# Per-image reuse of the value-magnitude record, with one range check per image and layer

A Trainium2 kernel in Tile, reviewed for correctness before it was run.

## The reference

~~~python
import numpy as np
import jax
import jax.numpy as jnp
def _softmax(x, axis=-1):
    return jax.nn.softmax(x, axis=axis)
def _gelu(x):
    return jax.nn.gelu(x, approximate=True)
def _silu(x):
    return jax.nn.silu(x)
def _sigmoid(x):
    return jax.nn.sigmoid(x)
def _layernorm(x, axis=-1, eps=1e-5):
    m = jnp.mean(x, axis=axis, keepdims=True)
    v = jnp.var(x, axis=axis, keepdims=True)
    return (x - m) / jnp.sqrt(v + eps)
def _scatter_add(tgt, idx, src, axis=0):
    return tgt.at[idx].add(src)
def _segment_sum(src, seg, n):
    return jax.ops.segment_sum(src, seg, n)
kernel_name = 'mk_conv_seq_d2_conv_nhwc256_a2aab9'
def setup_inputs(seed: int = 0):
    np.random.seed(seed)
    _w = jnp.asarray
    def _rec_inputs():
        import jax
        import jax.numpy as jnp
        _gk = jax.random.key(seed)
        x = -0.0002928 + 1 * jax.random.normal(jax.random.fold_in(_gk, 1), (4, 64, 64, 256), jnp.float32)
        return x
    x = _rec_inputs()
    def _L0_conv_setup():
        import jax, jax.numpy as jnp
        import numpy as np
        C = 256
        CQK = C // 8
        key = jax.random.key(seed)
        ks = jax.random.split(key, 8)
        B, H, W = (4, 64, 64)
        inputs = jax.random.normal(ks[0], (B, H, W, C), dtype=jnp.float32)
        s = 1.0 / np.sqrt(C)
        Wq = jax.random.normal(ks[1], (C, CQK), dtype=jnp.float32) * s
        bq = jnp.zeros((CQK,), dtype=jnp.float32)
        Wk = jax.random.normal(ks[2], (C, CQK), dtype=jnp.float32) * s
        bk = jnp.zeros((CQK,), dtype=jnp.float32)
        Wv = jax.random.normal(ks[3], (C, C), dtype=jnp.float32) * s
        bv = jnp.zeros((C,), dtype=jnp.float32)
        gamma = jnp.float32(0.7)
        return {'inputs': inputs, 'Wq': Wq, 'bq': bq, 'Wk': Wk, 'bk': bk, 'Wv': Wv, 'bv': bv, 'gamma': gamma}
    _L0_conv_all = _L0_conv_setup()
    _L0_conv_in = {k: v for k, v in _L0_conv_all.items() if k in ('Wq', 'bq', 'Wk', 'bk', 'Wv', 'bv', 'gamma', )}
    del _L0_conv_all
    def _L1_conv_setup():
        import jax, jax.numpy as jnp
        import numpy as np
        B, H, W, C = (4, 64, 64, 256)
        CQK, CV = (C // 8, C // 2)
        key = jax.random.key(seed)
        ks = jax.random.split(key, 5)
        s = lambda cin: 1.0 / np.sqrt(cin)
        return {'x': jax.random.normal(ks[0], (B, H, W, C), jnp.float32), 'Wf': jax.random.normal(ks[1], (C, CQK), jnp.float32) * s(C), 'bf': jnp.zeros((CQK,), jnp.float32), 'Wg': jax.random.normal(ks[2], (C, CQK), jnp.float32) * s(C), 'bg': jnp.zeros((CQK,), jnp.float32), 'Wh': jax.random.normal(ks[3], (C, CV), jnp.float32) * s(C), 'bh': jnp.zeros((CV,), jnp.float32), 'Wo': jax.random.normal(ks[4], (CV, C), jnp.float32) * s(CV), 'bo': jnp.zeros((C,), jnp.float32)}
    _L1_conv_all = _L1_conv_setup()
    _L1_conv_in = {k: v for k, v in _L1_conv_all.items() if k in ('Wf', 'bf', 'Wg', 'bg', 'Wh', 'bh', 'Wo', 'bo', )}
    del _L1_conv_all
    return {
        "x": x,
        "L0_conv_Wq": _L0_conv_in["Wq"],
        "L0_conv_bq": _L0_conv_in["bq"],
        "L0_conv_Wk": _L0_conv_in["Wk"],
        "L0_conv_bk": _L0_conv_in["bk"],
        "L0_conv_Wv": _L0_conv_in["Wv"],
        "L0_conv_bv": _L0_conv_in["bv"],
        "L0_conv_gamma": _L0_conv_in["gamma"],
        "L1_conv_Wf": _L1_conv_in["Wf"],
        "L1_conv_bf": _L1_conv_in["bf"],
        "L1_conv_Wg": _L1_conv_in["Wg"],
        "L1_conv_bg": _L1_conv_in["bg"],
        "L1_conv_Wh": _L1_conv_in["Wh"],
        "L1_conv_bh": _L1_conv_in["bh"],
        "L1_conv_Wo": _L1_conv_in["Wo"],
        "L1_conv_bo": _L1_conv_in["bo"],
    }
def reference(x, L0_conv_Wq, L0_conv_bq, L0_conv_Wk, L0_conv_bk, L0_conv_Wv, L0_conv_bv, L0_conv_gamma, L1_conv_Wf, L1_conv_bf, L1_conv_Wg, L1_conv_bg, L1_conv_Wh, L1_conv_bh, L1_conv_Wo, L1_conv_bo):
    import jax
    import jax.numpy as jnp
    def _L0_conv_ref(inputs, Wq, bq, Wk, bk, Wv, bv, gamma):
        import jax, jax.numpy as jnp
        import numpy as np
        C = 256
        CQK = C // 8
        B, H, W, Cin = inputs.shape
        N = H * W
        x = inputs.reshape(B, N, Cin)
        q = x @ Wq + bq
        k = x @ Wk + bk
        v = x @ Wv + bv
        energy = jnp.einsum('bnd,bmd->bnm', q, k)
        attn = jax.nn.softmax(energy, axis=-1)
        x_out = jnp.einsum('bnm,bmc->bnc', attn, v)
        out = gamma * x_out.reshape(B, H, W, Cin) + inputs
        return out
    def _L1_conv_ref(x, Wf, bf, Wg, bg, Wh, bh, Wo, bo):
        import jax, jax.numpy as jnp
        import numpy as np
        B, H, W, C = (4, 64, 64, 256)
        CQK, CV = (C // 8, C // 2)
        b, h, w, c = x.shape
        hw = h * w
        xt = x.reshape(b, hw, c)
        f = xt @ Wf + bf
        g = xt @ Wg + bg
        v = xt @ Wh + bh
        s = jnp.einsum('bqd,bkd->bqk', g, f)
        beta = jax.nn.softmax(s, axis=-1)
        o = jnp.einsum('bqk,bkd->bqd', beta, v)
        o = o @ Wo + bo
        return x + o.reshape(b, h, w, c)
    def _gn(v, G=32, eps=1e-5):
        B_, H_, W_, C_ = v.shape
        g = v.reshape(B_, H_, W_, G, C_ // G)
        m = jnp.mean(g, axis=(1, 2, 4), keepdims=True)
        s = jnp.var(g, axis=(1, 2, 4), keepdims=True)
        return ((g - m) / jnp.sqrt(s + eps)).reshape(v.shape)
    def _ln_c(v, eps=1e-6):
        m = jnp.mean(v, axis=-1, keepdims=True)
        s = jnp.var(v, axis=-1, keepdims=True)
        return (v - m) / jnp.sqrt(s + eps)
    def _ln_t(v, eps=1e-5):
        m = jnp.mean(v, axis=-1, keepdims=True)
        s = jnp.var(v, axis=-1, keepdims=True)
        return (v - m) / jnp.sqrt(s + eps)
    def _to_tokens(v):
        B_, H_, W_, C_ = v.shape
        return v.reshape(B_, H_ * W_, C_)
    def _from_tokens(t, like):
        return t.reshape(like.shape)
    x = _L0_conv_ref(x, L0_conv_Wq, L0_conv_bq, L0_conv_Wk, L0_conv_bk, L0_conv_Wv, L0_conv_bv, L0_conv_gamma)
    x = _L1_conv_ref(x, L1_conv_Wf, L1_conv_bf, L1_conv_Wg, L1_conv_bg, L1_conv_Wh, L1_conv_bh, L1_conv_Wo, L1_conv_bo)
    return x
~~~

## The kernel before

This version passed the check below.

Parts that the change does not touch are left out, as marked.

~~~python
from contextlib import ExitStack
import concourse.bass as bass
import concourse.tile as tile
from concourse import mybir
from concourse.masks import make_identity
from concourse._compat import with_exitstack
F32 = mybir.dt.float32
F32R = mybir.dt.float32r
I32 = mybir.dt.int32
AF = mybir.ActivationFunctionType
ALU = mybir.AluOpType
AX = mybir.AxisListType
P = 128
QB = 512
QB0 = 256
NT = QB // P
S = 32
DOWN = 2.0**-13
EPS = 2.0**-12
UP = 2.0**12
AHEAD = 3
OUT_AT = "5a 6b 11a 12b 13b 14b"
FIRST_OUT_AT = "2a 3a 5a 5b 5b 6b"
LATE_OUT_AT = "9b 10b 12b"
MOVED_AT = 1
KEEP, AHEAD_OF = 3, 1.0
Q_AHEAD = 6
VALUES_FROM = {7: 7 * 16 + 5, 6: 6 * 16 + 9}
VALUES_AT = [(0, ())] + [(2 * j - 2, (3, 7)) for j in range(1, 6)] + [(10, (1, 5, 9)), (13, (1, 5, 9))]
WIDE = 8
MANUAL_FROM = 8
SEEN_FROM, SEEN_EVERY = 17, 6
SPLIT1 = (0, 2, 4, 6, 8, 10, 12, 14)
MOVED_LAST = (2, 3, 4, 5, 6, 7, 8)
WHOLE_LAST = (12, 14)
MOVED_IMAGE = (2, 3, 5, 6, 8, 9, 11, 12)
MOVED_SUMS = (3, 5, 7, 9, 11, 14)
SUM_MIN, SUM_MAX, VALUE_MAX, GAMMA_MAX = 2.0**-64, 2.0**96, 2.0**16, 2.0**14
def general_path(tc, x, w0, w1, wo, bo, gamma, out):
    nc = tc.nc
    B, N, C = x.shape
    NCC, NB, NI = C // P, N // QB, N // (2 * P)
    D = w0[0].shape[1]
    CV = (w0[4].shape[1], w1[4].shape[1])
    with ExitStack() as ctx:
        const = ctx.enter_context(tc.tile_pool(name="g_const", bufs=1))
        data = ctx.enter_context(tc.tile_pool(name="g_data", bufs=1))
        work = ctx.enter_context(tc.tile_pool(name="g_work", bufs=2))
        ps_st = ctx.enter_context(tc.tile_pool(name="g_ps_st", bufs=2, space=bass.MemoryType.PSUM))
        ps_acc = ctx.enter_context(tc.tile_pool(name="g_ps_acc", bufs=1, space=bass.MemoryType.PSUM))
        ps_side = ctx.enter_context(tc.tile_pool(name="g_ps_side", bufs=2, space=bass.MemoryType.PSUM))
        ident = const.tile([P, P], F32, name="g_ident")
        make_identity(nc, ident)
        ones = const.tile([P, P], F32, name="g_ones")
        nc.vector.memset(ones, 1.0)
        sel = const.tile([P, P], F32, name="g_sel")
# ... lines 57 to 60 left out
        for l, (q_w, q_b, k_w, k_b, v_w, v_b) in enumerate((w0, w1)):
# ... lines 62 to 64 left out
            ):
                w_sb = const.tile([P, NCC, P], F32, name=f"g_w{what}{l}")
                nc.vector.memset(w_sb, 0.0)
                b_sb = const.tile([P, 1], F32, name=f"g_b{what}{l}")
# ... lines 69 to 75 left out
            v_sb = const.tile([P, NCC, CV[l]], F32, name=f"g_wv{l}")
            nc.sync.dma_start(v_sb, v_w.rearrange("(c p) d -> p c d", p=P))
            wv.append(v_sb)
            vb_sb = const.tile([P, CV[l]], F32, name=f"g_bv{l}")
            nc.sync.dma_start(vb_sb, v_b.partition_broadcast(P))
            bv.append(vb_sb)
        wo_sb = const.tile([P, C], F32, name="g_wo")
        nc.sync.dma_start(wo_sb, wo)
        bo_sb = const.tile([P, C], F32, name="g_bo")
        nc.sync.dma_start(bo_sb, bo.partition_broadcast(P))
        gamma_sb = const.tile([P, 1], F32, name="g_gamma")
        nc.sync.dma_start(gamma_sb, gamma.partition_broadcast(P))
        def side_psum(name):
            return ps_side.tile([P, QB], F32, tag="g_side", name=name)
        with tc.For_i(0, B, 1, name="g_images") as b:
            xT = []
            for j in range(NB):
                x_nat = work.tile([P, NT, C], F32, tag="g_x_nat", name=f"g_x_nat_{j}")
                src = x[bass.ds(b, 1), j * QB : (j + 1) * QB, :].rearrange("b (t p) c -> p (b t) c", p=P)
                nc.sync.dma_start(x_nat, src)
                xT.append(data.tile([P, NCC, QB], F32, tag="g_xT", bufs=NB, name=f"g_xT_{j}"))
# ... lines 97 to 101 left out
            for l in range(2):
                q_t, k_t, v_t = [], [], []
                for j in range(NB):
                    for dst, w_sb, b_sb, what in ((q_t, wq[l], bq[l], "q"), (k_t, wk[l], bk[l], "k")):
                        dst.append(data.tile([P, QB], F32, tag=f"g_{what}", bufs=NB, name=f"g_{what}_{l}_{j}"))
# ... lines 107 to 110 left out
                    v_t.append(data.tile([P, NT, CV[l]], F32, tag=f"g_v{l}", bufs=NB, name=f"g_v_{l}_{j}"))
# ... lines 112 to 119 left out
                for j in range(NB):
                    m8 = work.tile([P, NT, NB], F32, tag="g_m8", name=f"g_m8_{l}_{j}")
                    diag = work.tile([P, NT, P], F32, tag="g_diag", name=f"g_diag_{l}_{j}")
                    for t in range(NT):
                        for kb in range(NB):
# ... lines 125 to 128 left out
                            )
                            nc.vector.reduce_max(m8[:, t, kb : kb + 1], ps, axis=AX.X)
                        m = work.tile([P, 1], F32, tag="g_m", name=f"g_m_{l}_{j}_{t}")
                        nc.vector.reduce_max(m, m8[:, t, :], axis=AX.X)
                        nc.vector.tensor_scalar(diag[:, t, :], ident, m, None, ALU.mult)
                    ps = side_psum(f"g_psr_{l}_{j}")
                    nc.tensor.matmul(ps, sel, diag.rearrange("p t q -> p (t q)"), start=True, stop=True)
                    nc.vector.tensor_add(q_t[j], q_t[j], ps)
                    acc = ps_acc.tile([P, NCC, QB], F32, tag="g_acc", name=f"g_acc_{l}_{j}")
                    p_sum = work.tile([P, 2, QB], F32, tag="g_p_sum", name=f"g_p_sum_{l}_{j}")
                    for i in range(NI):
                        st = ps_st.tile([P, 2, QB], F32, tag="g_st", name=f"g_st_{l}_{j}_{i}")
# ... lines 141 to 147 left out
                        p = work.tile([P, 2, QB], F32, tag="g_p", name=f"g_p_{l}_{j}_{i}")
# ... lines 149 to 153 left out
                        for c in range(CV[l] // P):
                            for g in range(2):
                                kt = 2 * i + g
                                nc.tensor.matmul(
# ... lines 158 to 160 left out
                                    start=(kt == 0),
                                    stop=(kt == 2 * NI - 1),
                                )
                    ps = side_psum(f"g_pss_{l}_{j}")
                    for g in range(2):
                        nc.tensor.matmul(ps, ones, p_sum[:, g, :], start=(g == 0), stop=(g == 1))
                    r = work.tile([P, QB], F32, tag="g_r", name=f"g_r_{l}_{j}")
                    nc.vector.reciprocal(r, ps)
                    o_sb = work.tile([P, NCC, QB], F32, tag="g_o", name=f"g_o_{l}_{j}")
                    for c in range(CV[l] // P):
                        nc.vector.tensor_mul(o_sb[:, c, :], acc[:, c, :], r)
                    if l == 0:
                        nc.vector.tensor_scalar(o_sb, o_sb, gamma_sb, None, ALU.mult)
                        nc.vector.tensor_add(xT[j], xT[j], o_sb)
                        continue
                    y = work.tile([P, NT, C], F32, tag="g_y", name=f"g_y_{j}")
# ... lines 177 to 188 left out
def fast_path(ctx: ExitStack, tc: tile.TileContext, x, w0, w1, wo, bo, gamma, out, off):
    nc = tc.nc
    B, N, C = x.shape
    NCC = C // P
    NB = N // QB
    D = w0[0].shape[1]
    CV = (w0[4].shape[1], w1[4].shape[1])
    W = C + 2
    ROW = C + 4
    assert C == 2 * P and CV == (C, P) and D == 32 and N % QB == 0
    G = (4, 2)
    NQ = (N // QB0, N // QB)
    NI = (N // (G[0] * P), N // (G[1] * P))
    NS = QB0 // P
    NH = N // QB0
    split = [[l == 0 or i in SPLIT1 for i in range(NI[l])] for l in range(2)]
    V1 = NI[1] - sum(split[1])
    PER_LAYER = NQ[0] * NI[0]
    PER_IMAGE = 2 * PER_LAYER
    assert NQ[1] * NI[1] == PER_LAYER
    const = ctx.enter_context(tc.tile_pool(name="const", bufs=1))
    data = ctx.enter_context(tc.tile_pool(name="data", bufs=1))
    work = ctx.enter_context(tc.tile_pool(name="work", bufs=2))
    dram = ctx.enter_context(tc.tile_pool(name="dram", bufs=1, space=bass.MemoryType.DRAM))
    ps_main = ctx.enter_context(tc.tile_pool(name="ps_main", bufs=1, space=bass.MemoryType.PSUM))
    ps_side = ctx.enter_context(tc.tile_pool(name="ps_side", bufs=2, space=bass.MemoryType.PSUM))
    turned = {}
    def load_squares(key, tokens):
        t = work.tile([P, NCC, QB0], F32, tag="squares", bufs=2, name="squares_" + "_".join(map(str, key)))
        for c in range(NCC):
            for a in range(P // S):
                ch = c * P + a * S
                nc.sync.dma_start(
                    t[a * S : (a + 1) * S, c, :].rearrange("j (b i) -> j b i", i=S),
                    tokens[:, ch : ch + S].rearrange("(b j) i -> j b i", j=S),
                )
        turned[key] = t
    def load_half(b, h):
        if b < B and h < NH:
            load_squares((b, 0, h), x[b, h * QB0 : (h + 1) * QB0, :])
    rows = {}
    LEAD_BUFS = sum(split[1])
    LEAD = V1 // NS
    def load_first(h):
        if h < NH:
            tiles = []
            for n in range(h * NS, (h + 1) * NS):
                tiles.append(data.tile([P, C], F32, tag="v1", bufs=V1, name=f"x_nat_{n}"))
                nc.sync.dma_start(tiles[-1], x[0, n * P : (n + 1) * P, :])
            rows[0, 0, h] = (tiles, ident)
    ident = work.tile([P, NT, QB0], F32, tag="moved", bufs=1, name="ident")[:, 0, :P]
    for h in range(LEAD):
        load_first(h)
    make_identity(nc, ident)
    ident_dram = dram.tile([P, P], F32, name="ident_dram")
    nc.sync.dma_start(ident_dram, ident)
    ones = const.tile([P, 1], F32, name="ones")
    nc.vector.memset(ones, 1.0)
    quarters = const.tile([P, NT], F32, name="quarters")
    nc.vector.memset(quarters, 0.0)
    for t in range(NT):
        nc.vector.memset(quarters[t * S : (t + 1) * S, t : t + 1], 1.0)
    inverse = const.tile([P, 2, N // P], F32, name="inverse")
    seen_v = const.tile([P, 2, B * NH], F32, name="seen_v")
    down = const.tile([P, 1], F32, name="down")
    nc.vector.memset(down, -DOWN)
    nc.vector.memset(seen_v, 0.0)
    wqk, bqk, wv = [], [], []
    bv1 = const.tile([P, 1], F32, name="bv1")
    gamma_sb = const.tile([P, 1], F32, name="gamma")
    wo_sb = const.tile([P, C], F32, name="wo")
    for l, (q_w, q_b, k_w, k_b, v_w, v_b) in enumerate((w0, w1)):
        queue = (nc.scalar, nc.gpsimd)[l]
        w_sb = work.tile([P, NCC, 2 * D], F32, tag="small", bufs=4, name=f"wqk_whole{l}")
        b_sb = const.tile([P, 1], F32, name=f"bqk{l}")
        for g, w_dram, b_dram in ((0, q_w, q_b), (D, k_w, k_b)):
            queue.dma_start(w_sb[:, :, g : g + D], w_dram.rearrange("(c p) d -> p c d", p=P))
            queue.dma_start(b_sb[2 * D + g : 3 * D + g, :], b_dram.rearrange("(d o) -> d o", o=1))
        w_parts = const.tile([P, NCC, 4 * D], F32R, name=f"wqk{l}")
        high, low = w_parts[:, :, : 2 * D], w_parts[:, :, 2 * D :]
        nc.scalar.copy(high, w_sb)
        nc.vector.tensor_sub(low, w_sb, high.bitcast(F32))
        wqk.append(w_parts)
        bqk.append(b_sb)
        v_sb = const.tile([P, NCC, CV[l]], F32, name=f"wv{l}")
        queue.dma_start(v_sb, v_w.rearrange("(c p) d -> p c d", p=P))
        wv.append(v_sb)
    nc.gpsimd.dma_start(bv1, w1[5].rearrange("(c o) -> c o", o=1))
    nc.gpsimd.dma_start(wo_sb, wo)
    nc.gpsimd.dma_start(gamma_sb, gamma.partition_broadcast(P))
    def side_psum(name):
        return ps_side.tile([P, QB], F32, tag="side", name=name)
    v0 = []
    for j in range(NB):
        forms = {}
        for what, col in (("h", 1.0), ("l", 0.0), ("d", -EPS)):
            t = const.tile([P, NT, ROW], F32R, tag=f"v0{what}_{j}", name=f"v0{what}_{j}")
            nc.vector.memset(t[:, :, C : C + 1].bitcast(F32), col)
            nc.vector.memset(t[:, :, C + 1 : W].bitcast(F32), 0.0)
            forms[what] = t
        v0.append(forms)
    bias = dram.tile([2, C], F32, name="bias")
    def bias_unit():
        rows = work.tile([P, C], F32, tag="small", bufs=4, name="bias_v")
        nc.sync.dma_start(rows, w0[5].partition_broadcast(P))
        nc.vector.tensor_scalar(rows, rows, gamma_sb, None, ALU.mult)
        nc.sync.dma_start(bias[0:1, :], rows[0:1, :])
        wide_bias = work.tile([P, P], F32, tag="small", bufs=4, name="wide_bias")
        nc.vector.memset(wide_bias, 1.0)
        nc.vector.tensor_scalar(wide_bias, wide_bias, bv1, None, ALU.mult)
        ps = side_psum("ps_bias")[:, :C]
        nc.tensor.matmul(ps, wide_bias, wo_sb, start=True, stop=True)
        rows = work.tile([P, C], F32, tag="small", bufs=4, name="bias_o")
# ... lines 302 to 308 left out
    now = [-1]
    def put(n, slot, *stages):
        todo.setdefault((n, slot), []).extend(stages)
    def lead_psum(key, name, tag):
        if key < (0, 0, 2 * AHEAD):
            return ps_main.tile([P, QB], F32, tag=tag, name=name)
        return side_psum(name)
    def transpose_stages(b, l, h):
        key = (b, l, h)
        lead = b == l == 0 and h % 2 == 1
        def turn():
            tag = "v1_parts" if lead else "xT"
            xT[key] = data.tile([P, NCC, QB0], F32, tag=tag, bufs=LEAD_BUFS if lead else 1, name=f"xT_{b}_{l}_{h}")
# ... lines 322 to 332 left out
        def cut():
            x_parts[key] = [
                (data if lead else work).tile(
# ... lines 336 to 349 left out
    def qk_stages(b, l, h):
# ... lines 351 to 367 left out
        def take():
            t["parts"] = data.tile(
# ... lines 370 to 380 left out
            nc.scalar.copy(t["parts"][top, :], t["parts"][bottom, :].bitcast(F32))
        def rest():
            parts = t["parts"]
            nc.vector.tensor_sub(parts[bottom, :], parts[bottom, :].bitcast(F32), parts[top, :].bitcast(F32))
            if part == 0:
                qk_dram[b, l, j] = dram.tile([2, 2, D, QB], F32, name=f"qk_dram_{b}_{l}_{j}")
            nc.sync.dma_start(qk_dram[b, l, j].rearrange("h w d n -> (h w d) n")[:, cols], parts.bitcast(F32))
            if part == 1:
                stored[b, l, j] = now[0]
            if b == l == 0:
                near = parts.rearrange("(h w d) n -> h w d n", h=2, w=2)
                load_k(b, l, j, cols, near)
                if h == 0:
                    load_q(b, l, j, cols, near)
        return multiply, take, add, cut, rest
    def v_stages(b, l, h):
        key = (b, l, h)
        j, part = divmod(h, 2)
        t = {}
        cut_v = split[l][h if l == 1 else 0]
        def multiply():
            t["ps"] = ps = lead_psum(key, f"psv_{b}_{l}_{h}", "pair")[:, : NS * CV[l]].rearrange("p (t c) -> p t c", c=CV[l])
            for n in range(NS):
                for c in range(NCC):
                    nc.tensor.matmul(
                        ps[:, n, :],
                        xT[key][:, c, n * P : (n + 1) * P],
                        wv[l][:, c, :],
                        start=(c == 0),
                        stop=(c == NCC - 1),
                    )
        def look(high, seen):
            ps = side_psum(f"look_{b}_{h}").rearrange("p (t c) -> p t c", c=C)
            nc.scalar.activation(ps, high.bitcast(F32), AF.Abs, accum_out=seen)
        def take():
            ps = t["ps"]
            seen = seen_v[:, l, b * NH + h : b * NH + h + 1]
            if cut_v:
                if l == 0:
                    tiles = slice(part * NS, (part + 1) * NS)
                    t["forms"] = [v0[j][what][:, tiles, :C] for what in ("h", "l", "d")]
                else:
                    v = data.tile([P, 3 * NS, P], F32R, tag="v1_parts", bufs=sum(split[1]), name=f"v_{b}_{h}")
                    t["forms"] = [v[:, n * NS : (n + 1) * NS, :] for n in range(3)]
                    v_t[b, h] = dict(zip("hld", t["forms"]))
                if b == B - 1 and h in WHOLE_LAST and l == 1:
                    v_whole[h] = (
                        const.tile([P, G[1], P], F32, tag=kept_whole, name=f"v_whole_{h}")
                        if h == NH - 2
                        else work.tile([P, G[1], P], F32, tag="moved", bufs=1, name=f"v_whole_{h}")
                    )
                    nc.scalar.copy(v_whole[h], ps)
                nc.scalar.activation(t["forms"][0], ps, AF.Copy, scale=1.0 - DOWN)
                if b == l == 0:
                    put(SEEN_FROM + SEEN_EVERY * h, "b", lambda: look(t["forms"][0], seen))
                else:
                    nc.scalar.activation(t["forms"][1], ps, AF.Abs, accum_out=seen)
            else:
                v_t[b, h] = data.tile([P, G[1], P], F32, tag="v1", bufs=V1, name=f"v_{b}_{h}")
                nc.scalar.copy(v_t[b, h], ps)
                nc.scalar.activation(ps, ps, AF.Abs, accum_out=seen)
        def rest():
            if cut_v:
                high, low, d = t["forms"]
                nc.vector.scalar_tensor_tensor(d, high.bitcast(F32), -1.0 - EPS, t["ps"], ALU.mult, ALU.add)
                nc.vector.scalar_tensor_tensor(low, d.bitcast(F32), UP, high.bitcast(F32), ALU.mult, ALU.add)
        return multiply, take, rest
    def project_stages(b, l, h):
        return transpose_stages(b, l, h), qk_stages(b, l, h), v_stages(b, l, h)
    def load_rows(dst, parts, which, order):
        for n, h in enumerate(order):
            nc.gpsimd.dma_start(dst[n * D : (n + 1) * D, :], parts[h, which])
    def load_q(b, l, j, cols=slice(0, QB), parts=None):
        if (b, l, j) not in q_t:
            q_t[b, l, j] = data.tile([P, QB], F32R, tag="q", bufs=2, name=f"q_{b}_{l}_{j}")
        parts = qk_dram[b, l, j].bitcast(F32R) if parts is None else parts
        load_rows(q_t[b, l, j][:, cols], parts, 0, (0, 0, 1, 1))
    def load_k(b, l, j, cols=slice(0, QB), parts=None):
        if (b, l, j) not in k_t:
            k_t[b, l, j] = data.tile([P, QB], F32R, tag="k", bufs=NB, name=f"k_{b}_{l}_{j}")
        parts = qk_dram[b, l, j].bitcast(F32R) if parts is None else parts
        load_rows(k_t[b, l, j][:, cols], parts, 1, (0, 1, 0, 1))
    def nothing():
        pass
    moved_until, in_slot = [0.0, 0.0], {}
    last_block = B * PER_IMAGE - NI[1]
    free_at = {n: -1.0 for n in range(WIDE)}
    free_at.update({(j, what): -1.0 for j in (NB - 2, NB - 1) for what in "hld"})
# ... lines 469 to 471 left out
    def wide(name, until, dtype=F32):
        step = now[0] % PER_IMAGE - PER_LAYER
        until_step = until - (now[0] - now[0] % PER_IMAGE) - PER_LAYER
        def may_have(k):
            if isinstance(k, int):
                return True
            if isinstance(k, str):
                return step >= 0 and now[0] // PER_IMAGE == B - 1
            if dtype != F32R or step < 0:
                return False
            return now[0] // PER_IMAGE == B - 1 or until_step < VALUES_FROM[k[0]]
        which = min((k for k in free_at if may_have(k)), key=free_at.get)
        free_at[which] = until
        while any(held is not None and held == in_slot.get(which) for _, _, _, held in later_sums):
            later_sums.pop(0)[2]()
        in_slot[which] = name
        if isinstance(which, str):
            return const.tile([P, NT, QB0], dtype, tag=which, name=name)
        if not isinstance(which, int):
            return v0[which[0]][which[1]][:, :, :C]
        return work.tile([P, NT, QB0], dtype, tag=f"wide{which}", bufs=1, name=name)
    def small(name):
        return work.tile([P, C], F32, tag="small", bufs=4, name=name)
    class Step:
        def __init__(self, b, l, j, i):
            self.n = b * PER_IMAGE + l * PER_LAYER + j * NI[l] + i
            self.b, self.l, self.j, self.i = b, l, j, i
            self.first, self.last = i == 0, i == NI[l] - 1
            self.split = split[l][i]
            self.of_last = self.n >= last_block
            if self.of_last and i in WHOLE_LAST:
                self.split = False
# ... lines 504 to 506 left out
        def scores(self):
            b, l, j, i = self.b, self.l, self.j, self.i
            n = 2 * QB // G[l]
            q0 = j * n % QB
            index = j * NI[1] + i
            in_pair = index > 0 and index % 2 == 0 if l == 1 else b > 0 and j == i == 0
            tag = "pair" if in_pair else "st"
            st = ps_main.tile([P, G[l], n], F32, tag=tag, name=f"st_{self.key}")
# ... lines 515 to 534 left out
        def move_sum(self):
            b, j, i = self.b, self.j, self.i
            if self.l == 1 and i in self.moved:
                order, both = self.moved.index(i), 1 + self.late
                if order < both:
                    tag = accumulators[2 * (j % 2) + order] if self.late else "moved"
                    pool = const if self.late else work
                    moved_sums[b, j, order] = pool.tile(
                        [P, NT, QB0], F32, tag=tag, bufs=1, name=f"p_sum_moved_{b}_{j}_{order}"
# ... lines 544 to 549 left out
        def cut_low(self):
            if self.split:
                self.low = wide(f"low_{self.key}", self.n + 0.7, F32R)
                nc.vector.tensor_sub(self.low, self.p, self.high.bitcast(F32))
        def cut_both(self):
            if self.split:
                self.d = wide(f"d_{self.key}", self.n + (1.0 if self.l == 0 else 1.9), F32R)
                nc.vector.scalar_tensor_tensor(
                    self.d, self.low.bitcast(F32), -UP, self.high.bitcast(F32), ALU.mult, ALU.add
                )
        def add_up(self, p_sum):
            if self.l == 0 or self.i in self.moved:
                return
            kept = [i for i in range(NI[1]) if i not in self.moved]
            if self.i == kept[0]:
                first_p.append(self.p)
                return
            def issue():
                other = first_p.pop(0) if self.i == kept[1] else p_sum
                nc.vector.tensor_add(p_sum, other, self.p)
            later_sums.append((1.15, self.n + (KEEP if self.n < last_block else 0), issue, f"p_{self.key}"))
        def products_first(self, acc, s, what):
            p, v, which = {
                "h": (self.high, "h", 0), "l": (self.low, "l", 0), "d": (self.d, "d", 1)
            }[what]
            width = C if what == "l" and not self.last else W
            for g in range(G[0]):
# ... lines 577 to 582 left out
                )
        def products_second(self, acc, parts, halves=(slice(0, QB // QB0),), between=None):
            v = v_t[self.b, self.i]
            if self.of_last and self.i in v_whole:
                v = v_whole[self.i]
            last_split = max(i for i in SPLIT1 if not (self.of_last and i in WHOLE_LAST))
            for part in parts:
                p, v_part, which, first, last = {
                    "h": lambda: (self.high, v["h"], 0, self.i == SPLIT1[0], False),
                    "l": lambda: (self.low, v["l"], 0, False, self.i == last_split),
                    "d": lambda: (self.d, v["d"], 1, False, False),
                    "whole": lambda: (self.p, v, 1, self.i == 1, self.last),
                }[part]()
                for cols in halves:
# ... lines 597 to 609 left out
    def take_first(b, j, acc, o, s):
        o.append(work.tile([P, W], F32, tag="o", name=f"o_{b}_{j}_{s}"))
        nc.scalar.activation(o[s], acc[2 * s][:, :W], AF.Copy, scale=1.0 + EPS)
    def end_first(b, j, acc, o, n_next):
# ... lines 614 to 618 left out
        def residual(s):
            def issue():
                n = j * NS + s
                g = work.tile([P, 1], F32, tag="g", name=f"g_{key}_{s}")
                nc.vector.reciprocal(inverse[:, 0, n : n + 1], o[s][:, C : C + 1])
                nc.vector.tensor_mul(g, inverse[:, 0, n : n + 1], gamma_sb)
                x_new = small(f"x1_{key}_{s}")
                if j == NQ[0] - 1:
                    if s == 0:
                        rows[b, 1, NH - 1] = ([], idents.pop(b))
                    rows[b, 1, NH - 1][0].append(x_new)
                nc.vector.scalar_tensor_tensor(x_new, o[s][:, :C], g, x_old[s], ALU.mult, ALU.add)
                if part == 0 and s == 0:
                    x1_dram[b, jj] = dram.tile([QB, C], F32, name=f"x1_dram_{b}_{jj}")
# ... lines 633 to 637 left out
        if j < NQ[0] - 1:
            put(n_next + 1, "b", residual(0))
            put(n_next + 2, "b", residual(1))
        else:
            put(n_next, "a", residual(0))
            put(n_next, "b", residual(1))
    def take_first_two(b, j, acc):
        o = []
        for h in range(QB // QB0):
            o.append(work.tile([P, W], F32, tag="o", name=f"o_{b}_{j}_{h}"))
            nc.scalar.activation(o[h][:, :QB0], acc[0][:, h * QB0 : (h + 1) * QB0], AF.Copy, scale=1.0 + EPS)
        return o
    def end_second(b, j, acc, p_sum, o, n_next):
        key = f"{b}_{j}"
        sums = [None]
        def add_moved():
            nc.vector.tensor_add(p_sum, p_sum, moved_sums[b, j, 0])
        def fold():
            sums[0] = data.tile([P, QB], F32, tag="xT", bufs=1, name=f"sums_{key}")
# ... lines 657 to 664 left out
        def store():
            held["dram"] = dram.tile([P, QB], F32, name=f"sums_dram_{key}")
            nc.sync.dma_start(held["dram"], sums[0])
        def gather():
            held["rows"] = data.tile([P, NT, P], F32, tag="xT", bufs=1, name=f"rows_{key}")
# ... lines 670 to 688 left out
        def output(h):
# ... lines 690 to 693 left out
            def give():
                for s in range(NS):
                    t = h * NS + s
                    y = small(f"y_{key}_{t}")
                    nc.scalar.activation(y, held[h][:, s, :], AF.Copy, scale=inverse[:, 1, n + t : n + t + 1])
                    row = j * QB + t * P
# ... lines 700 to 702 left out
        if wait:
            put(n_next + MOVED_AT, "b", lambda: later_sums.append((1.15, n_next + 3, add_moved, None)))
            put(n_next + MOVED_AT, "b", lambda: later_sums.append((0.6, n_next + 4, fold, f"p_sum_{b}_{j}")))
        else:
            put(n_next, "b", add_moved)
            put(n_next + 1, "b", fold)
        out_at = out_at.split()
        put_all(n_next, " ".join(out_at[:-3]), (store, gather, add_rows))
        count_at, *outputs_at = [int(at[:-1]) for at in out_at[-3:]]
        put(n_next + count_at, "b", count)
        put(n_next + count_at + 1, "a", divide)
        for h, at in enumerate(outputs_at):
            multiply, give = output(h)
            put(n_next + at, "b", multiply)
            put(n_next + at + 1, "b", give)
    ending = {}
    def load_last_rows():
        ending["x"] = []
        for h in range(QB // QB0):
            t = work.tile([P, NS, C], F32, tag="squares", bufs=2, name=f"x_last_{h}")
# ... lines 723 to 725 left out
    def last_sums(p_sum):
        for p in (steps[-2].p, moved_sums[B - 1, NQ[1] - 1, 0], steps[-1].p):
            nc.vector.tensor_add(p_sum, p_sum, p)
        ending["sums"] = sums = data.tile([P, QB], F32, tag="xT", bufs=1, name="sums_last")
        nc.vector.tensor_add(sums.rearrange("p (a n) -> p a n", n=QB0), p_sum[:, :NS, :], p_sum[:, NS:, :])
    def last_denominators():
# ... lines 732 to 737 left out
        in_range(inverse[:, 1, -NT:])
        nc.vector.tensor_scalar(low, size, 1.0, None, ALU.is_lt)
    def count_off():
        count = side_psum("count")[:1, :1]
        nc.tensor.matmul(count, ones, low, start=True, stop=True)
        nc.scalar.copy(off, count)
    def last_outputs(acc, o):
        halves = range(QB // QB0)
        ps = [ps_main.tile([P, 2, QB], F32, tag=("st", "pair")[h], name=f"pso_last_{h}") for h in halves]
# ... lines 747 to 764 left out
    for h in range(2 * AHEAD):
        run(lead[h][1] + lead[h][2])
        run([u for x in lead[h + 2 : h + 3] for u in x[0]])
    steps = [Step(b, l, j, i) for b in range(B) for l in range(2) for j in range(NQ[l]) for i in range(NI[l])]
    where = {(s.b, s.l, s.j, s.i): n for n, s in enumerate(steps)}
    def put_all(n, at, stages):
        for where, stage in zip(at.split(), stages):
            put(n + int(where[:-1]), where[-1], stage)
    def put_half(n, b, h, at):
        (turn, cut, rest), qk, v = project_stages(b, 1, h)
        load = nothing if h == NH - 1 else lambda: load_squares((b, 1, h), x1_rows(b, h))
        put_all(n, at, (load, turn, cut, rest, qk[0], qk[1], qk[2], qk[3], qk[4], v[0], v[1], v[2]))
    def put_next(n, b, h, at):
        (turn, cut, rest), qk, v = project_stages(b, 0, h)
        def keep():
            turn()
            xT_dram[b, h] = dram.tile([P, NCC, QB0], F32, name=f"xT_dram_{b}_{h}")
            nc.sync.dma_start(xT_dram[b, h], xT[b, 0, h])
        load = lambda: load_half(b, h)
        put_all(n, at, (load, keep, cut, rest, qk[0], qk[1], qk[2], qk[3], qk[4]))
    def put_values(m, b, h):
        v = v_stages(b, 0, h)
        def fetch():
            xT[b, 0, h] = work.tile([P, NCC, QB0], F32, tag="squares", bufs=2, name=f"xT_again_{b}_{h}")
            nc.sync.dma_start(xT[b, 0, h], xT_dram[b, h])
        put(m - 3, "a", fetch)
        put(m, "b", v[0])
        put(m + 1, "a", v[1])
        put(m + 1, "b", v[2])
    idents = {}
    def load_ident(b):
        idents[b] = work.tile([P, P], F32, tag="ident", bufs=1, name=f"ident_{b}")
        nc.sync.dma_start(idents[b], ident_dram)
    def plan(n, b, l, j):
        if l == 0 and j == NQ[0] // 2:
            put(n, "b", lambda: load_ident(b))
        if l == 0 and j >= 1:
            put_half(n, b, j - 1, "3b 5b 5b 6b 7b 8a 8b 8b 9b 8b 9a 11b")
            if b + 1 < B:
                put_next(n, b + 1, j - 1, "0b 1b 1b 2b 3b 4a 4b 4b 5b")
        if l == 1:
            if j == 0:
                put_half(n, b, NH - 1, "2b 3a 3b 4a 5b 6a 6b 6b 7a 7b 8a 8b")
            if b + 1 < B:
                if j == 0:
                    put_next(n, b + 1, NH - 1, "9b 11a 11b 12a 13b 14a 14b 14b 15b")
                else:
                    first, at = VALUES_AT[j]
                    for k, m in enumerate(at):
                        put_values(n + m, b + 1, first + k)
    def x1_rows(b, h):
        jj, part = divmod(h, QB // QB0)
        return x1_dram[b, jj][part * QB0 : (part + 1) * QB0, :]
    steps[0].scores()
    steps[1].scores()
    steps[0].cut_low()
    beyond = Step(B, 0, 0, 0)
    beyond.scores, beyond.split = nothing, False
    keys = [(b, l, j) for b in range(B) for l in range(2) for j in range(NB)][NB:]
    acc, p_sum, o = None, None, []
    tensor_clock, vector_clock = 0.0, 0.0
    put(1, "b", bias_unit)
    size = const.tile([P, 1], F32, name="size")
    low = const.tile([P, 1], F32, name="low")
    def in_range(sums_inverse):
        n = sums_inverse.shape[-1]
        good = small("good")[:, :n]
        nc.vector.tensor_scalar(good, sums_inverse, 1.0 / SUM_MAX, None, ALU.is_ge)
        nc.vector.scalar_tensor_tensor(good, sums_inverse, 1.0 / SUM_MIN, good, ALU.is_le, ALU.mult)
        nc.vector.tensor_reduce(low, good, AX.X, ALU.min)
        nc.vector.tensor_mul(size, size, low)
    def sizes():
        nc.vector.tensor_mul(size, gamma_sb, gamma_sb)
        nc.vector.tensor_scalar(size, size, GAMMA_MAX**2, None, ALU.is_le)
    def seen_values():
        nc.vector.tensor_scalar(seen_v, seen_v, VALUE_MAX, None, ALU.is_le)
        nc.vector.tensor_reduce(low, seen_v, AX.XY, ALU.min)
        nc.vector.tensor_mul(size, size, low)
    put(PER_LAYER - NI[0], "b", sizes)
    for b in range(B):
        put(b * PER_IMAGE + PER_LAYER + 5, "b", lambda: in_range(inverse[:, 0, :]))
        if b < B - 1:
            put((b + 1) * PER_IMAGE + NI[0] + 2, "b", lambda: in_range(inverse[:, 1, :]))
    put(last_block - 5 * NI[1] + 5, "b", seen_values)
    put(last_block + 12, "b", lambda: in_range(inverse[:, 1, :-NT]))
    put(last_block + 10, "b", load_last_rows)
    for n, s in enumerate(steps):
        if s.first:
            plan(n, s.b, s.l, s.j)
    ordered = ExitStack()
    for n, s in enumerate(steps):
        now[0] = n
        b, l, j = s.b, s.l, s.j
        if n == last_block:
            tc.mark_branch_hint_location("in_range", "LikelyTaken", mybir.ALL_ENGINES)
        if n == MANUAL_FROM:
            ordered.enter_context(tc.manual_schedule())
        if s.first:
            o = []
            acc = [ps_main.tile([P, QB], F32, tag=f"acc{a}", name=f"acc{a}_{b}_{l}_{j}") for a in range(2)]
            if l == 0:
                pair = ps_main.tile([P, 2, QB], F32, tag="pair", name=f"acc_pair_{b}_{j}")
                acc += [pair[:, a, :] for a in range(2)]
            if l == 1:
                p_sum = wide(f"p_sum_{b}_{j}", n + NI[1] + MOVED_AT + 2.5)
        if l == 0 and s.i == NI[0] - 3:
            x_res[b, j] = []
            for t in range(NS):
                x_res[b, j].append(small(f"x_res_{b}_{j}_{t}"))
                row = (j * NS + t) * P
                nc.sync.dma_start(x_res[b, j][t], x[b, row : row + P, :])
                nc.sync.dma_start(out_rows(b, j, t), bias[1, :].partition_broadcast(P))
        if l == 0 and s.i == NI[0] - 2:
            for t in range(NS):
                nc.gpsimd.dma_start(x_res[b, j][t], bias[0, :].partition_broadcast(P), accum_op=ALU.add)
        ahead = steps[n + Q_AHEAD] if n + Q_AHEAD < len(steps) else None
        if ahead is not None and ahead.first:
            k = (ahead.b, ahead.l, ahead.j * (QB0, QB)[ahead.l] // QB)
            if k not in q_t:
                load_q(*k)
# ... lines 885 to 905 left out
        if l == 1:
# ... lines 907 to 916 left out
            while later_sums and (later_sums[0][1] <= n or vector_clock + later_sums[0][0] <= tensor_clock + AHEAD_OF):
                took, _, issue, _ = later_sums.pop(0)
                issue()
                vector_clock += took
            behind = steps[n - 1] if not s.first and steps[n - 1].split else None
            if s.last and behind:
                behind.products_second(acc, ("d",))
# ... lines 924 to 935 left out
        else:
# ... lines 937 to 946 left out
            if s.last:
                end_first(b, j, acc, o, n + 1)
        over = (min(s.i + 2, NI[l] - 1) + 1) * G[l] // NT if j == NQ[l] - 1 else 0
        while keys and stored.get(keys[0], n + 1) <= n and (keys[0][:2] == (b, l) or keys[0][2] < over):
            load_k(*keys.pop(0))
# ... lines 952 to 954 left out
def tile_two_attention_layers(tc: tile.TileContext, *args):
    nc = tc.nc
    with tc.tile_pool(name="flag", bufs=1) as pool:
        off = pool.tile([1, 1], I32, name="off")
# ... lines 959 to 964 left out
_INS = [
# ... lines 966 to 969 left out
def kernel(**inputs):
# ... lines 971 to 975 left out
    for name in _INS:
# ... lines 977 to 980 left out
        a[name] = nc.dram_tensor(f"in_{name}", v.shape, mybir.dt.from_np(v.dtype), kind="ExternalInput").ap()
    shape = inputs["x"].shape
    out = nc.dram_tensor("out", shape, F32, kind="ExternalOutput").ap()
# ... lines 984 to 999 left out
~~~

## The change

The fast path records a sum of absolute values for each half block of value projections, so that it can hand over to the general path if any are too large. The change shrinks that record from one column per image and half to one column per half, reused by every image. To allow this, each layer's columns are tested once per image: after that image has filled them and before the next image writes them. Each test reduces to a flag per partition and is multiplied into the running `size` flag.

~~~diff
--- before.py
+++ after.py
@@ -248,9 +248,9 @@
     nc.vector.memset(quarters, 0.0)
     for t in range(NT):
         nc.vector.memset(quarters[t * S : (t + 1) * S, t : t + 1], 1.0)
     inverse = const.tile([P, 2, N // P], F32, name="inverse")
-    seen_v = const.tile([P, 2, B * NH], F32, name="seen_v")
+    seen_v = const.tile([P, 2, NH], F32, name="seen_v")
     down = const.tile([P, 1], F32, name="down")
     nc.vector.memset(down, -DOWN)
     nc.vector.memset(seen_v, 0.0)
     wqk, bqk, wv = [], [], []
@@ -413,9 +413,9 @@
             ps = side_psum(f"look_{b}_{h}").rearrange("p (t c) -> p t c", c=C)
             nc.scalar.activation(ps, high.bitcast(F32), AF.Abs, accum_out=seen)
         def take():
             ps = t["ps"]
-            seen = seen_v[:, l, b * NH + h : b * NH + h + 1]
+            seen = seen_v[:, l, h : h + 1]
             if cut_v:
                 if l == 0:
                     tiles = slice(part * NS, (part + 1) * NS)
                     t["forms"] = [v0[j][what][:, tiles, :C] for what in ("h", "l", "d")]
@@ -835,18 +835,20 @@
         nc.vector.tensor_mul(size, size, low)
     def sizes():
         nc.vector.tensor_mul(size, gamma_sb, gamma_sb)
         nc.vector.tensor_scalar(size, size, GAMMA_MAX**2, None, ALU.is_le)
-    def seen_values():
-        nc.vector.tensor_scalar(seen_v, seen_v, VALUE_MAX, None, ALU.is_le)
-        nc.vector.tensor_reduce(low, seen_v, AX.XY, ALU.min)
+    def seen_values(l):
+        good = small("good")[:, :NH]
+        nc.vector.tensor_scalar(good, seen_v[:, l, :], VALUE_MAX, None, ALU.is_le)
+        nc.vector.tensor_reduce(low, good, AX.X, ALU.min)
         nc.vector.tensor_mul(size, size, low)
     put(PER_LAYER - NI[0], "b", sizes)
     for b in range(B):
+        put(b * PER_IMAGE + PER_LAYER - 12, "b", lambda: seen_values(0))
         put(b * PER_IMAGE + PER_LAYER + 5, "b", lambda: in_range(inverse[:, 0, :]))
+        put(b * PER_IMAGE + PER_LAYER + NI[1] + 6, "b", lambda: seen_values(1))
         if b < B - 1:
             put((b + 1) * PER_IMAGE + NI[0] + 2, "b", lambda: in_range(inverse[:, 1, :]))
-    put(last_block - 5 * NI[1] + 5, "b", seen_values)
     put(last_block + 12, "b", lambda: in_range(inverse[:, 1, :-NT]))
     put(last_block + 10, "b", load_last_rows)
     for n, s in enumerate(steps):
         if s.first:
~~~

## The check

The check is the build for the chip, then a run in the instruction-level simulator with its race detector on. The run must end, and the outputs must be finite and agree with the reference within bounds. The ways it can end:

A. it passes
B. a data race: two accesses to the same memory (SBUF, PSUM or DRAM) that nothing orders, a PSUM bank conflict among them
C. a semaphore race: a wait that different increments can meet, or an increment or clear that is not ordered with a wait and can change what the wait sees
D. deadlock or hang: instructions wait on each other for ever, whether the build finds the cycle, the simulator stops, or the run times out
E. NaN or inf turns up in an output or on the way
F. wrong values: finite, but they differ from the reference by more than the check allows
G. a read of memory that was never written or still holds another tile's data, or an access out of bounds
H. the build refuses the kernel: no space, an operand or instruction that the hardware rules do not allow, or a check of the builder such as low-precision accumulation
I. the chip stops the program with an error

## The review, before the run

Constants for B=4, N=4096: `NI` = (8, 16), `NQ` = (16, 8), `NH` = 16, `PER_LAYER` = 128, `PER_IMAGE` = 256.

**Layer 0 columns of `seen_v`.**
- Image 0 writes them through `look`, at `SEEN_FROM + SEEN_EVERY * h`, which is steps 17 to 107. The check is at 128 - 12 = 116, after all sixteen.
- Image b+1 writes them through `put_values` during layer 1 of image b. `take` comes one step after `m`, so the writes run from 256b+148 (j=1, m=3) to 256b+250 (j=7, m=9).
- Image b is read at 256b+116, before those writes. Image b+1 is read at 256b+372, after them. Safe.

**Layer 1 columns.**
- `put_half` places `v[1]` at "9a", so h = 0 to 14 are written at 256b+17 to 256b+129. The last half uses "8a" of layer 1, which is 256b+136.
- The check is at 128 + 16 + 6 = 256b+150. The next image first writes at 256b+273. Safe.

**Ordering of ScalarE writes and VectorE reads.** `seen_v` is one Tile tile, so read-after-write and write-after-read waits are generated. Manual scheduling fixes the issue order, not the dependencies.

**Shapes and indices.** `seen_v[:, l, h : h + 1]` stays within NH = 16. `good` is `[P, 16]` and reduces over X into `low` `[P, 1]`, as `in_range` already does.

**Slots of `small` (4).** At step 116 the `x_res` tiles of block 13 were consumed at 113 and 114, and those of block 14 are first loaded at 117. Only two `x1_` tiles can still be leaving by DMA. At 256b+150 no other `small` tile competes: that image's output rows come at 256b+155 or later. `good` dies within `seen_values`, so no slot cycle appears.

**Numerics.** Even if `accum_out` added to the old column, four sums of roughly 400 stay far below `VALUE_MAX` = 65536. The attention arithmetic is untouched.

**The flag `size`: the place that deserves the least trust.** `size = const.tile([P, 1], F32, name="size")` has no memset. Its first full write is in `sizes`, with `nc.vector.tensor_mul(size, gamma_sb, gamma_sb)`, placed by `put(PER_LAYER - NI[0], "b", sizes)`. That is step 128 - 8 = 120.

The new `put(b * PER_IMAGE + PER_LAYER - 12, "b", lambda: seen_values(0))` runs for b=0 at step 116. Its last line, `nc.vector.tensor_mul(size, size, low)`, reads `size` four steps before anything has written it. The `put` order in the source does not help, because `todo` is keyed by step.

In the earlier version every reader of `size` came later: the first `in_range` at 133, and `seen_values` at `last_block - 5 * NI[1] + 5`. The new layer 0 check of image 0 is the first instruction to touch the tile. No shown line initialises `size` earlier.

The tile would get its slot from that same instruction's write, while the input bytes have never been written. The simulator holds NaN there, so this is an uninitialised read.

At step 120 `sizes` overwrites the product. The final flag could therefore be finite, and only image 0's layer 0 verdict would be lost. That leaves a small chance of passing if the read goes unnoticed. It could also be reported as a NaN on the way rather than as an unwritten read. Placing `sizes` before step 116 would cure it.

**Chances.** A 0.11, B 0.02, C 0.01, D 0.03, E 0.22, F 0.02, G 0.53, H 0.05, I 0.01.

Forecast: G

## The result

The version read memory that it had not written, or went out of bounds.

~~~text
RuntimeError: Attempt to read data for sbuf tensor size_472 (id: 101) accessed memory that's uninitialized
~~~

## The repair

A later version passed the same check. Against the failing version:

~~~diff
--- before.py
+++ after.py
@@ -835,19 +835,19 @@
         nc.vector.tensor_mul(size, size, low)
     def sizes():
         nc.vector.tensor_mul(size, gamma_sb, gamma_sb)
         nc.vector.tensor_scalar(size, size, GAMMA_MAX**2, None, ALU.is_le)
     def seen_values(l):
         good = small("good")[:, :NH]
         nc.vector.tensor_scalar(good, seen_v[:, l, :], VALUE_MAX, None, ALU.is_le)
         nc.vector.tensor_reduce(low, good, AX.X, ALU.min)
         nc.vector.tensor_mul(size, size, low)
-    put(PER_LAYER - NI[0], "b", sizes)
+    put(PER_LAYER - 14, "b", sizes)
     for b in range(B):
         put(b * PER_IMAGE + PER_LAYER - 12, "b", lambda: seen_values(0))
         put(b * PER_IMAGE + PER_LAYER + 5, "b", lambda: in_range(inverse[:, 0, :]))
         put(b * PER_IMAGE + PER_LAYER + NI[1] + 6, "b", lambda: seen_values(1))
         if b < B - 1:
             put((b + 1) * PER_IMAGE + NI[0] + 2, "b", lambda: in_range(inverse[:, 1, :]))
     put(last_block + 12, "b", lambda: in_range(inverse[:, 1, :-NT]))
     put(last_block + 10, "b", load_last_rows)
     for n, s in enumerate(steps):
~~~

## Why

**The fault.** The flag `size` is a `[P, 1]` tile allocated by `size = const.tile([P, 1], F32, name="size")`, with no memset shown. Its only initialiser among the printed lines is `sizes`. That function first writes the whole tile with `nc.vector.tensor_mul(size, gamma_sb, gamma_sb)` and then turns it into a 0 or 1. `in_range` and `seen_values` multiply into it with `nc.vector.tensor_mul(size, size, low)`, which reads `size` before writing it, and the ending reads it with `nc.vector.tensor_scalar(low, size, 1.0, None, ALU.is_lt)`.

These functions run when the step under which `put` filed them is reached, not where they stand in the source. With N = 4096, `NI[0]` is 4096 / (4 · 128) = 8, `NQ[0]` is 16 and `PER_LAYER` is 128.

- `put(PER_LAYER - NI[0], "b", sizes)` files the initialiser at step 120.
- `put(b * PER_IMAGE + PER_LAYER - 12, "b", lambda: seen_values(0))` files the new check for b = 0 at step 116.
- The first `in_range` is filed at 128 + 5 = 133.

At step 116 `seen_values(0)` fills `good` and reduces it into `low`. Both of those are written before they are read. Its last line then reads `size`, which nothing has written. The simulator stops there and names a tensor `size_472` as uninitialized.

Before the change the order was sound. The earliest reader was `in_range` at 133, and the single `seen_values` stood at `last_block - 5 * NI[1] + 5`, which is 1008 - 80 + 5 = 933. The change added a reader four steps ahead of the initialiser and left the initialiser in place.

**The repair.** One line differs: `put(PER_LAYER - 14, "b", sizes)`. It moves the initialiser to step 114, two steps ahead of the new check. `gamma_sb` is loaded in the prologue, so the input of `sizes` does not depend on the step.

This is a cure and not a silencing. At step 120, `sizes` would have overwritten whatever the step 116 product had left. The layer 0 verdict of image 0 would have been lost even if the read had been tolerated. No later printed check tests it again in time: the next layer 0 check is at step 372, and image 1 reuses the same columns of `seen_v` from step 148 on. With `sizes` at 114, the verdict is multiplied into a valid flag and stays there. A memset of `size` to 1 in the prologue would have removed the message but kept the overwrite (not run).

**What has nothing to do with it.** The repair leaves unchanged the smaller `seen_v`, the index `seen_v[:, l, h : h + 1]`, the `good` tile, the layer 1 check and the positions of the layer 0 checks. That version passes, so none of them failed this check.

**What the evidence does not settle.** The lines that take work from `todo` and run it are left out, so the emission order by step is inferred. The meaning of `put(n, slot, ...)` and a repair that changes only a step number both support it. The message names the tensor but no instruction. That the reader is the step 116 product follows from its having the lowest step number among the printed uses of `size`.

## On a chip

Probably no harm for the check's inputs, and a quiet loss of protection for others (not run). By the code, the stale bytes read at step 116 are overwritten in full by `sizes` at step 120, so no garbage would survive, but oversized layer 0 values in image 0 would no longer clear the flag through this check. This rests on the code alone.

## The review in hindsight

The review was right, and the message names the tile it distrusted most. The deciding step was to turn the `put` positions into numbers, 116 for the new check and 120 for `sizes`. It then noted that "The `put` order in the source does not help, because `todo` is keyed by step." The source lists `sizes` just above the loop that adds the checks, and reading in that order would have hidden the fault.

It also compared the readers of `size` in the earlier version, at 133 and later, which showed that the old placement had been sufficient. Its remark that `sizes` would overwrite the product and lose one verdict explains why moving `sizes` is the proper repair. Its proposed cure, `sizes` before step 116, is what the later version does.

The checks it closed as safe, the timing of the `seen_v` columns and the `small` slots, agree with the repaired version, which passes without touching them.

## What to carry to other kernels

When a change splits one late check into several earlier ones, list every tile the check reads and updates, running flags and accumulators included, and compare the first use of each with its initialiser. In code that files work under step numbers, do this with the computed numbers, because source order need not be execution order. An initialiser that runs after the first update also erases that update, so moving it earlier is the repair to look for; adding a second initial value would leave the loss in place.
